# A change to a kernel

A Trainium2 kernel in Tile for eight cores. Each change is traced through the code before it is run; then its result is given, and at the end why.

## The inputs

From the reference program:

~~~python
kernel_name = 'mk_macaron_d2_jaxref_r8_dedac5'
~~~

The reference program's inputs, by name, type and shape, before any split over the cores:

~~~text
L0_attn_x: bfloat16 [16, 512, 128]
L0_attn_Wq: bfloat16 [128, 128]
L0_attn_Wk: bfloat16 [128, 32]
L0_attn_Wv: bfloat16 [128, 32]
L0_attn_Wo: bfloat16 [128, 128]
L0_ffn_Win: bfloat16 [128, 64]
L0_ffn_bin_: bfloat16 [64]
L0_ffn_W1: bfloat16 [64, 16]
L0_ffn_b1: bfloat16 [64, 16]
L0_ffn_W2: bfloat16 [64, 16]
L0_ffn_b2: bfloat16 [64]
L0_ffn_Wout: bfloat16 [64, 128]
L0_ffn_bout: bfloat16 [128]
L1_attn_W_toP: bfloat16 [128, 64]
L1_attn_W_U: bfloat16 [128, 64, 4]
L1_attn_W_F: bfloat16 [128, 64]
L1_attn_W_V: bfloat16 [64, 4]
L1_attn_W_lam: bfloat16 [64, 64]
L1_attn_B_mat: bfloat16 [64, 64]
L1_attn_C_mat: bfloat16 [64, 64]
L1_attn_W_fromP: bfloat16 [64, 128]
L1_ffn_gate_w: bfloat16 [8, 128]
L1_ffn_w1: bfloat16 [8, 128, 512]
L1_ffn_w2: bfloat16 [8, 512, 128]
~~~

## The kernel

This version passes the check below.

~~~python
import numpy as np
import concourse.bass as bass
from concourse import mybir
from concourse.kernels.custom_comms.mesh import tile_mesh_allgather_device
F32 = mybir.dt.float32
F16 = mybir.dt.float16
BF = mybir.dt.bfloat16
AF = mybir.ActivationFunctionType
OP = mybir.AluOpType
AX = mybir.AxisListType
P = 128
NB = 2
NT = 7
NIT = 6
def input_shard_spec():
    return {"L0_attn_x": (("core_a", "core_b", "hbm"), None, None)}
def _consts():
    p = np.arange(P)
    t = np.arange(512, dtype=np.float32)
    inv = 1.0 / 10000.0 ** (np.arange(4, dtype=np.float32) / 4.0)
    fr = t[None, :] * inv[(p % 8) % 4][:, None]
    ident = np.eye(P)
    upper = (p[:, None] < p[None, :]).astype(np.float32)
    ones = np.ones((P, P))
    iota1 = np.tile(np.repeat(np.arange(1, P + 1), 2)[None, :], (P, 1))
    h = np.concatenate([ident, upper, ones, iota1, np.cos(fr), np.sin(fr)], axis=1).astype(np.float16)
    hm = ((p[:, None] % 32) // 8 == np.arange(4)[None, :]).astype(np.float32)
    gm = (p[:, None] // 32 == np.arange(4)[None, :]).astype(np.float32)
    grid = np.concatenate(
        [np.repeat((np.arange(1, NT + 1) / 8.0 * 8.0 ** (-it)), 8) for it in range(NIT)]
    )
    f = np.concatenate([hm, np.full((P, 4), -0.5), gm, np.tile(grid[None, :], (P, 1))], axis=1).astype(np.float32)
    return h, f
def kernel(tc, ins, outs):
    nc = tc.nc
    out = outs[0]
    ch, cf = _consts()
    ch_d = nc.inline_tensor(ch, name="consth")
    cf_d = nc.inline_tensor(cf, name="constf")
    with (
        nc.allow_low_precision("fp16 operands"),
        tc.sbuf_pool(name="w", bufs=1) as wp,
        tc.sbuf_pool(name="wk", bufs=2) as wk,
        tc.psum_pool(name="big", bufs=2) as pbig,
        tc.psum_pool(name="acc", bufs=4) as pacc,
    ):
        X = [wp.tile([P, 4, P], F32, name=f"X{n}") for n in range(NB)]
        xin = [wp.tile([P, 4, P], BF, name=f"xin{n}") for n in range(NB)]
        for n in range(NB):
            nc.sync.dma_start(out=xin[n][:], in_=ins["L0_attn_x"][n].rearrange("(b p) d -> p b d", p=P))
        CH = wp.tile([P, ch.shape[1]], F16, name="CH")
        nc.sync.dma_start(out=CH[:], in_=ch_d[:, :])
        CF = wp.tile([P, cf.shape[1]], F32, name="CF")
        nc.sync.dma_start(out=CF[:], in_=cf_d[:, :])
        ident = CH[:, 0:128]
        upper = CH[:, 128:256]
        ones = CH[:, 256:384]
        iota2 = CH[:, 384:640]
        cosT = CH[:, 640:1152]
        sinT = CH[:, 1152:1664]
        hmask = CF[:, 0:4]
        mhalf = CF[:, 4:8]
        gmask = CF[:, 8:12]
        grid = [CF[:, 12 + 56 * it:12 + 56 * (it + 1)] for it in range(NIT)]
        def load(name, shape, src, eng=None):
            t = wp.tile(shape, BF, name=name)
            (eng or nc.sync).dma_start(out=t[:], in_=src)
            return t
        I = ins
        Win = load("Win", [P, 64], I["L0_ffn_Win"][:, :])
        W1b = load("W1b", [P, 1024], I["L0_ffn_W1"][:, :].flatten().partition_broadcast(P))
        W18 = load("W18", [8, P], I["L0_ffn_W1"][:, :].flatten().rearrange("(c p) -> c p", p=P))
        b18 = load("b18", [8, P], I["L0_ffn_b1"][:, :].flatten().rearrange("(c p) -> c p", p=P))
        W28 = load("W28", [8, P], I["L0_ffn_W2"][:, :].flatten().rearrange("(c p) -> c p", p=P))
        bin8 = load("bin8", [8, 8], I["L0_ffn_bin_"][:].rearrange("(c m) -> c m", m=8))
        b2c = load("b2c", [64, 1], I["L0_ffn_b2"][:].unsqueeze(1))
        Wout = load("Wout", [64, P], I["L0_ffn_Wout"][:, :])
        bout = load("bout", [1, P], I["L0_ffn_bout"][:].unsqueeze(0))
        WoutR = wp.tile([P, 8, P], BF, name="WoutR")
        for m in range(8):
            nc.sync.dma_start(
                out=WoutR[16 * m:16 * m + 16, :, :],
                in_=I["L0_ffn_Wout"][:, :].rearrange("(c m) d -> m c d", m=8)[m:m + 1].broadcast_to([16, 8, P]),
            )
        Wq = load("Wq", [P, 16, 8], I["L0_attn_Wq"][:, :].rearrange("d (h e) -> d h e", e=8))
        Wk = load("Wk", [P, 4, 8], I["L0_attn_Wk"][:, :].rearrange("d (h e) -> d h e", e=8))
        Wv = load("Wv", [P, 32], I["L0_attn_Wv"][:, :])
        Wo = load("Wo", [P, P], I["L0_attn_Wo"][:, :])
        gw = load("gw", [8, P], I["L1_ffn_gate_w"][:, :])
        WtoP = load("WtoP", [P, 64], I["L1_attn_W_toP"][:, :])
        WU = load("WU", [P, 64, 4], I["L1_attn_W_U"][:, :, :])
        WVb = load("WVb", [P, 64, 4], I["L1_attn_W_V"][:, :].flatten().partition_broadcast(P).rearrange("p (a b) -> p a b", b=4))
        Wlam = wp.tile([P, 64], BF, name="Wlam")
        nc.sync.dma_start(out=Wlam[64:128, :], in_=I["L1_attn_W_lam"][:, :])
        Bm = load("Bm", [64, 64], I["L1_attn_B_mat"][:, :])
        Cm = load("Cm", [64, 64], I["L1_attn_C_mat"][:, :])
        Wfp = load("Wfp", [64, P], I["L1_attn_W_fromP"][:, :])
        w1 = wp.tile([P, 8, 512], BF, name="w1")
        w2 = wp.tile([P, 32, P], BF, name="w2")
        for g in range(4):
            nc.sync.dma_start(out=w1[:, 2 * g:2 * g + 2, :], in_=I["L1_ffn_w1"][2 * g:2 * g + 2].rearrange("e d f -> d e f"))
        for g in range(4):
            nc.sync.dma_start(out=w2[:, 8 * g:8 * g + 8, :], in_=I["L1_ffn_w2"][2 * g:2 * g + 2].rearrange("e (t p) d -> p (e t) d", p=P))
        for n in range(NB):
            nc.vector.tensor_copy(out=X[n][:], in_=xin[n][:])
        A = wp.tile([P, 64, 16], F16, name="A")
        nc.vector.tensor_tensor(out=A[:], in0=Win[:].unsqueeze(2).broadcast_to([P, 64, 16]),
                                in1=W1b[:].rearrange("p (m h) -> p m h", h=16), op=OP.mult)
        bias8 = wp.tile([8, 2, P], F32, name="bias8")
        nc.vector.tensor_tensor(out=bias8[:, 0, :].rearrange("p (m h) -> p m h", h=16),
                                in0=bin8[:].unsqueeze(2).broadcast_to([8, 8, 16]),
                                in1=W18[:].rearrange("p (m h) -> p m h", h=16), op=OP.mult)
        nc.vector.tensor_tensor(out=bias8[:, 0, :], in0=bias8[:, 0, :], in1=b18[:], op=OP.add)
        nc.vector.tensor_scalar(out=bias8[:, 1, :], in0=W28[:], scalar1=0.5, scalar2=None, op0=OP.mult)
        i32f = wp.tile([8, 8], F32, name="i32f")
        nc.vector.tensor_copy(out=i32f[:], in_=ident[0:8, 0:8])
        pb = pacc.tile([P, 16], F32, name="pb", tag="acc")
        nc.tensor.transpose(pb[:, 0:8], bias8[:, 0, :], i32f[:])
        nc.tensor.transpose(pb[:, 8:16], bias8[:, 1, :], i32f[:])
        fcol = wp.tile([P, 16], F32, name="fcol")
        nc.vector.tensor_copy(out=fcol[:], in_=pb[:])
        W2o = wp.tile([P, 8, P], F16, name="W2o")
        for c in range(8):
            nc.vector.tensor_scalar(out=W2o[:, c, :], in0=WoutR[:, c, :], scalar1=fcol[:, 8 + c:9 + c], scalar2=None, op0=OP.mult)
        pr = pacc.tile([1, P], F32, name="pr", tag="acc")
        nc.tensor.matmul(pr[:], lhsT=b2c[:], rhs=Wout[:], start=True, stop=True)
        brow = wp.tile([1, 4, P], F16, name="brow")
        brf = wp.tile([1, P], F32, name="brf")
        nc.vector.tensor_tensor(out=brf[:], in0=pr[:], in1=bout[:], op=OP.add)
        nc.vector.tensor_scalar(out=brow[:], in0=brf[:].unsqueeze(1).broadcast_to([1, 4, P]), scalar1=0.5, scalar2=None, op0=OP.mult)
        Wqr = wp.tile([P, 16, 8], BF, name="Wqr")
        nc.gpsimd.tensor_scalar(out=Wqr[:, :, 0:4], in0=Wq[:, :, 4:8], scalar1=-1.0, scalar2=None, op0=OP.mult)
        nc.gpsimd.tensor_copy(out=Wqr[:, :, 4:8], in_=Wq[:, :, 0:4])
        Wkp = wp.tile([P, 4, 4, 8], BF, name="Wkp")
        nc.gpsimd.tensor_copy(out=Wkp[:], in_=Wk[:].unsqueeze(2).broadcast_to([P, 4, 4, 8]))
        Wkr = wp.tile([P, 16, 8], BF, name="Wkr")
        Wkp16 = Wkp[:].rearrange("p a b c -> p (a b) c")
        nc.gpsimd.tensor_scalar(out=Wkr[:, :, 0:4], in0=Wkp16[:, :, 4:8], scalar1=-1.0, scalar2=None, op0=OP.mult)
        nc.gpsimd.tensor_copy(out=Wkr[:, :, 4:8], in_=Wkp16[:, :, 0:4])
        VA = [wp.tile([P, 4, 4, 9], F16, name=f"VA{n}") for n in range(NB)]
        for n in range(NB):
            nc.gpsimd.memset(VA[n][:, :, :, 8:9], 1.0)
        WtF = wp.tile([P, 2, 64], F16, name="WtF")
        tmpU = wp.tile([P, 64, 4], F32, name="tmpU")
        nc.gpsimd.tensor_tensor(out=tmpU[:], in0=WU[:], in1=WVb[:], op=OP.mult)
        sU = wp.tile([P, 64], F32, name="sU")
        nc.vector.tensor_reduce(out=sU[:], in_=tmpU[:], axis=AX.X, op=OP.add)
        nc.gpsimd.tensor_tensor(out=WtF[:, 0, :], in0=sU[:], in1=WtoP[:], op=OP.add)
        WF = load("WF", [P, 64], I["L1_attn_W_F"][:, :])
        nc.gpsimd.tensor_copy(out=WtF[:, 1, :], in_=WF[:])
        pl = pacc.tile([P, 1], F32, name="pl", tag="acc")
        nc.tensor.matmul(pl[64:128, :], lhsT=Wlam[64:128, :], rhs=ones[64:128, 0:1], start=True, stop=True)
        lamb = wp.tile([P, 1], F32, name="lamb")
        nc.vector.tensor_scalar(out=lamb[64:128, :], in0=pl[64:128, :], scalar1=0.25, scalar2=None, op0=OP.mult)
        identb = wp.tile([64, 64], BF, name="identb")
        nc.gpsimd.tensor_copy(out=identb[:], in_=ident[0:64, 0:64])
        pc = pacc.tile([64, 64], BF, name="pc", tag="acc")
        nc.tensor.transpose(pc[:], Cm[:], identb[:])
        CT = wp.tile([64, 64], BF, name="CT")
        nc.vector.tensor_copy(out=CT[:], in_=pc[:])
        pcf = pacc.tile([P, P], F32, name="pcf", tag="acc")
        nc.tensor.matmul(pcf[64:128, :], lhsT=CT[:], rhs=Wfp[:], start=True, stop=True)
        WH = wp.tile([P, P], F16, name="WH")
        nc.vector.tensor_copy(out=WH[64:128, :], in_=pcf[64:128, :])
        nc.gpsimd.tensor_copy(out=WH[0:64, :], in_=Wfp[:])
        pg = pacc.tile([P, 8], F32, name="pg", tag="acc")
        gwh = wp.tile([8, P], F16, name="gwh")
        nc.gpsimd.tensor_copy(out=gwh[:], in_=gw[:])
        pg2 = pacc.tile([P, 8], F16, name="pg2", tag="acc")
        nc.tensor.transpose(pg2[:], gwh[:], ident[0:8, 0:8])
        gT = wp.tile([P, 8], F16, name="gT")
        nc.vector.tensor_copy(out=gT[:], in_=pg2[:])
        def lnorm(n):
            st = wk.tile([P, 4, 6], F32, name="st")
            mv = wk.tile([P, 4, 2], F32, name="mv")
            for b in range(4):
                nc.vector.bn_stats(out=st[:, b, :], in_=X[n][:, b, :])
            for b in range(4):
                nc.vector.bn_aggr(out=mv[:, b, :], in_=st[:, b, :])
            ve = wk.tile([P, 4], F32, name="ve")
            rs = wk.tile([P, 4], F32, name="rs")
            nc.gpsimd.tensor_scalar(out=ve[:], in0=mv[:, :, 1], scalar1=1e-5, scalar2=None, op0=OP.add)
            nc.gpsimd.tensor_tensor(out=rs[:], in0=ve[:], in1=mhalf, op=OP.pow)
            xn = wk.tile([P, 4, P], F16, name="xn")
            for b in range(4):
                nc.vector.tensor_scalar(out=xn[:, b, :], in0=X[n][:, b, :], scalar1=mv[:, b, 0:1],
                                        scalar2=rs[:, b:b + 1], op0=OP.subtract, op1=OP.mult)
            pt = pacc.tile([P, 4, P], F16, name="pt", tag="acc")
            for b in range(4):
                nc.tensor.transpose(pt[:, b, :], xn[:, b, :], ident)
            xnT = wk.tile([P, 512], F16, name="xnT")
            nc.scalar.copy(out=xnT[:], in_=pt[:].rearrange("p b d -> p (b d)"))
            return xn, xnT
        def resid(n, acc):
            nc.vector.tensor_tensor(out=X[n][:], in0=acc[:], in1=X[n][:], op=OP.add)
        def ffn(n):
            xn, xnT = lnorm(n)
            Af = A[:].rearrange("p m h -> p (m h)")
            H = wk.tile([P, 8, 512], F16, name="H")
            for c2 in range(4):
                ph = pbig.tile([P, 2, 512], F32, name="ph", tag="big")
                for j in range(2):
                    c = 2 * c2 + j
                    nc.tensor.matmul(ph[:, j, :], lhsT=Af[:, c * P:(c + 1) * P], rhs=xnT[:], start=True, stop=True)
                    if j == 0:
                        nc.vector.tensor_scalar(out=H[:, c, :], in0=ph[:, j, :], scalar1=fcol[:, c:c + 1], scalar2=0.0,
                                                op0=OP.add, op1=OP.max)
                    else:
                        nc.scalar.activation(out=H[:, c, :], in_=ph[:, j, :], func=AF.Relu, bias=fcol[:, c:c + 1])
            po = pacc.tile([P, 4, P], F32, name="po", tag="acc")
            nc.tensor.matmul(po[:].rearrange("p b d -> p (b d)"), lhsT=ones[0:1, :], rhs=brow[:].rearrange("p b d -> p (b d)"),
                             start=True, stop=False, skip_group_check=True)
            for c in range(8):
                for b in range(4):
                    nc.tensor.matmul(po[:, b, :], lhsT=H[:, c, b * P:(b + 1) * P], rhs=W2o[:, c, :], start=False,
                                     stop=(c == 7 and b == 3), skip_group_check=True)
            resid(n, po)
        def attn(n):
            xn, xnT = lnorm(n)
            QK = []
            for nm, wa, wb in (("q", Wq, Wqr), ("k", Wkp, Wkr)):
                p0 = pbig.tile([P, 2, 512], F32, name="pq", tag="big")
                fl = (lambda t: t[:].rearrange("p a b -> p (a b)")) if nm == "q" else (lambda t: t[:].rearrange("p a b c -> p (a b c)"))
                nc.tensor.matmul(p0[:, 0, :], lhsT=fl(wa), rhs=xnT[:], start=True, stop=True)
                nc.tensor.matmul(p0[:, 1, :], lhsT=wb[:].rearrange("p a b -> p (a b)"), rhs=xnT[:], start=True, stop=True)
                t1 = wk.tile([P, 512], F32, name="t1")
                t2 = wk.tile([P, 512], F32, name="t2")
                nc.vector.tensor_tensor(out=t1[:], in0=p0[:, 0, :], in1=cosT, op=OP.mult)
                nc.vector.tensor_tensor(out=t2[:], in0=p0[:, 1, :], in1=sinT, op=OP.mult)
                r = wk.tile([P, 512], F16, name="r" + nm)
                nc.vector.tensor_tensor(out=r[:], in0=t1[:], in1=t2[:], op=OP.add)
                QK.append(r)
            qT, kT = QK
            KX = wk.tile([P, 4, 512], F16, name="KX")
            for i in range(4):
                nc.vector.tensor_scalar(out=KX[:, i, :], in0=kT[:], scalar1=hmask[:, i:i + 1], scalar2=None, op0=OP.mult)
            QG = wk.tile([P, 4, 512], F16, name="QG")
            for c in range(4):
                nc.vector.tensor_scalar(out=QG[:, c, :], in0=qT[:], scalar1=gmask[:, c:c + 1], scalar2=None, op0=OP.mult)
            pv = pacc.tile([P, 4, 32], F32, name="pv", tag="acc")
            for b in range(4):
                nc.tensor.matmul(pv[:, b, :], lhsT=xnT[:, b * P:(b + 1) * P], rhs=Wv[:], start=True, stop=True)
            nc.vector.tensor_copy(out=VA[n][:, :, :, 0:8], in_=pv[:].rearrange("p b (c e) -> p b c e", e=8))
            Y = [pacc.tile([P, 2, 16, 9], F32, name=f"Y{g}", tag="acc") for g in range(2)]
            started = [False, False]
            tiles = [[(0, 512)], [(1, 384)], [(2, 256), (3, 128)]]
            for i in range(4):
                for cp in range(2):
                    for tl in tiles:
                        ps = pbig.tile([P, 2, 512], F32, name="ps", tag="big")
                        tot = sum(w for _, w in tl)
                        for cc in range(2):
                            c = 2 * cp + cc
                            off = 0
                            for kb, w in tl:
                                nc.tensor.matmul(ps[:, cc, off:off + w], lhsT=KX[:, i, kb * P:(kb + 1) * P],
                                                 rhs=QG[:, c, kb * P:512], start=True, stop=True,
                                                 skip_group_check=True)
                                off += w
                        pe = wk.tile([P, 2, 512], BF, name="pe", bufs=4)
                        nc.scalar.activation(out=pe[:, :, 0:tot], in_=ps[:, :, 0:tot], func=AF.Exp, scale=8 ** -0.5)
                        off = 0
                        for kb, w in tl:
                            nc.gpsimd.affine_select(out=pe[:, :, off:off + P], in_=pe[:, :, off:off + P],
                                                    pattern=[[0, 2], [1, P]], compare_op=OP.is_ge, fill=0.0, base=0,
                                                    channel_multiplier=-1)
                            off += w
                        for cc in range(2):
                            c = 2 * cp + cc
                            h = 4 * c + i
                            off = 0
                            for kb, w in tl:
                                for qb in range(kb, 4):
                                    g, gq = divmod(qb, 2)
                                    nc.tensor.matmul(Y[g][:, gq, h, :], lhsT=pe[:, cc, off + (qb - kb) * P:off + (qb - kb + 1) * P],
                                                     rhs=VA[n][:, kb, c, :], start=not started[g], stop=False, skip_group_check=True)
                                    started[g] = True
                                off += w
            rec = wk.tile([P, 4, 16], F32, name="rec")
            yn = wk.tile([P, 4, 16, 8], F16, name="yn")
            for g in range(2):
                nc.vector.reciprocal(out=rec[:, 2 * g:2 * g + 2, :], in_=Y[g][:, :, :, 8])
                for gq in range(2):
                    b = 2 * g + gq
                    nc.vector.tensor_tensor(out=yn[:, b], in0=Y[g][:, gq, :, 0:8],
                                            in1=rec[:, b, :].unsqueeze(2).broadcast_to([P, 16, 8]), op=OP.mult)
            pt = pacc.tile([P, 4, P], F16, name="pt2", tag="acc")
            for b in range(4):
                nc.tensor.transpose(pt[:, b, :], yn[:, b].rearrange("p h e -> p (h e)"), ident)
            yT = wk.tile([P, 4, P], F16, name="yT")
            nc.vector.tensor_copy(out=yT[:], in_=pt[:])
            po = pacc.tile([P, 4, P], F32, name="po", tag="acc")
            for b in range(4):
                nc.tensor.matmul(po[:, b, :], lhsT=yT[:, b, :], rhs=Wo[:], start=True, stop=True, skip_group_check=True)
            resid(n, po)
        def scan(n):
            xn, xnT = lnorm(n)
            p0 = pacc.tile([P, 512], F32, name="ptf", tag="acc")
            nc.tensor.matmul(p0[:], lhsT=WtF[:].rearrange("p a b -> p (a b)"), rhs=xnT[:], start=True, stop=True)
            TS = wk.tile([P, 512], F16, name="TS")
            th = wk.tile([P, 512], F16, name="th")
            nc.vector.tensor_copy(out=TS[0:64, :], in_=p0[0:64, :])
            nc.scalar.activation(out=th[64:128, :], in_=p0[64:128, :], func=AF.Tanh, scale=0.5)
            pu = pbig.tile([P, 2, 512], F32, name="pu", tag="big")
            nc.tensor.matmul(pu[64:128, 0, :], lhsT=Wlam[64:128, :], rhs=th[64:128, :], start=True, stop=True)
            nc.tensor.matmul(pu[64:128, 1, :], lhsT=Bm[:], rhs=TS[0:64, :], start=True, stop=True)
            lam = wk.tile([P, 512], F32, name="lam")
            nc.scalar.activation(out=lam[64:128, :], in_=pu[64:128, 0, :], func=AF.Tanh, scale=0.25, bias=lamb[64:128, :])
            nc.vector.tensor_scalar(out=lam[64:128, :], in0=lam[64:128, :], scalar1=0.5, scalar2=0.5, op0=OP.mult, op1=OP.add)
            nc.vector.tensor_tensor_scan(out=TS[64:128, :], data0=lam[64:128, :], data1=pu[64:128, 1, :], initial=0.0,
                                         op0=OP.mult, op1=OP.add)
            po = pacc.tile([P, 4, P], F32, name="po", tag="acc")
            for b in range(4):
                nc.tensor.matmul(po[:, b, :], lhsT=TS[:, b * P:(b + 1) * P], rhs=WH[:], start=True, stop=True, skip_group_check=True)
            resid(n, po)
        def moe(n):
            xn, xnT = lnorm(n)
            pg = pacc.tile([P, 4, 8], F32, name="pgs", tag="acc")
            for b in range(4):
                nc.tensor.matmul(pg[:, b, :], lhsT=xnT[:, b * P:(b + 1) * P], rhs=gT[:], start=True, stop=True, skip_group_check=True)
            mx = wk.tile([P, 4], F32, name="mx")
            nc.vector.tensor_reduce(out=mx[:], in_=pg[:], axis=AX.X, op=OP.max)
            es = wk.tile([P, 4, 8], F32, name="es")
            nc.vector.tensor_tensor(out=es[:], in0=pg[:], in1=mx[:].unsqueeze(2).broadcast_to([P, 4, 8]), op=OP.subtract)
            nc.scalar.activation(out=es[:], in_=es[:], func=AF.Exp)
            sm = wk.tile([P, 4], F32, name="sm")
            nc.vector.tensor_reduce(out=sm[:], in_=es[:], axis=AX.X, op=OP.add)
            nc.vector.reciprocal(out=sm[:], in_=sm[:])
            pp = wk.tile([P, 4, 8], F32, name="pp")
            nc.vector.tensor_tensor(out=pp[:], in0=es[:], in1=sm[:].unsqueeze(2).broadcast_to([P, 4, 8]), op=OP.mult)
            p16 = wk.tile([P, 4, 8], F16, name="p16")
            nc.gpsimd.tensor_scalar(out=p16[:], in0=pp[:], scalar1=0.5, scalar2=None, op0=OP.mult)
            lo = wk.tile([P, 8], F32, name="lo")
            nc.vector.memset(lo[:], 0.0)
            for it in range(NIT):
                g3 = grid[it].rearrange("p (t e) -> p t e", e=8)
                if it == 0:
                    thr = g3
                else:
                    th_t = wk.tile([P, NT, 8], F32, name="thr")
                    nc.vector.tensor_tensor(out=th_t[:], in0=lo[:].unsqueeze(1).broadcast_to([P, NT, 8]), in1=g3, op=OP.add)
                    thr = th_t[:]
                cmp = wk.tile([P, 4, NT, 8], F16, name="cmp")
                for b in range(0, 1):
                    nc.vector.tensor_tensor(out=cmp[:], in0=pp[:].unsqueeze(2).broadcast_to([P, 4, NT, 8]),
                                            in1=thr.unsqueeze(1).broadcast_to([P, 4, NT, 8]), op=OP.is_ge)
                pcn = pacc.tile([P, NT, 8], F32, name="pcn", tag="acc")
                for b in range(4):
                    nc.tensor.matmul(pcn[:].rearrange("p t e -> p (t e)"), lhsT=ones, rhs=cmp[:, b].rearrange("p t e -> p (t e)"),
                                     start=(b == 0), stop=(b == 3))
                ge = wk.tile([P, NT, 8], F32, name="ge")
                nc.vector.tensor_scalar(out=ge[:], in0=pcn[:], scalar1=127.5, scalar2=8.0 ** (-it) / 8.0, op0=OP.is_ge, op1=OP.mult)
                dl = wk.tile([P, 8], F32, name="dl")
                nc.vector.tensor_reduce(out=dl[:], in_=ge[:].rearrange("p t e -> p e t"), axis=AX.X, op=OP.add)
                lo2 = wk.tile([P, 8], F32, name="lo")
                nc.vector.tensor_tensor(out=lo2[:], in0=lo[:], in1=dl[:], op=OP.add)
                lo = lo2
            m = wk.tile([P, 4, 8], F16, name="m")
            nc.vector.tensor_tensor(out=m[:], in0=pp[:], in1=lo[:].unsqueeze(1).broadcast_to([P, 4, 8]), op=OP.is_ge)
            mf = m[:].rearrange("p b e -> p (b e)")
            pcs = pacc.tile([P, 32], F32, name="pcs", tag="acc")
            nc.tensor.matmul(pcs[:], lhsT=upper, rhs=mf, start=True, stop=False, skip_group_check=True)
            for s in range(1, 4):
                nc.tensor.matmul(pcs[:, 8 * s:32], lhsT=ones, rhs=mf[:, 0:32 - 8 * s], start=False, stop=(s == 3), skip_group_check=True)
            slot = wk.tile([P, 32], F16, name="slot")
            nc.vector.scalar_tensor_tensor(out=slot[:], in0=pcs[:], scalar=1.0, in1=mf, op0=OP.add, op1=OP.mult)
            S = wk.tile([P, 4, 4, P, 2], F16, name="S", bufs=1)
            for b in range(4):
                nc.vector.tensor_tensor(out=S[:, b].rearrange("p q j k -> p q j k"),
                                        in0=iota2.rearrange("p (j k) -> p j k", k=2).unsqueeze(1).broadcast_to([P, 4, P, 2]),
                                        in1=slot[:, 8 * b:8 * b + 8].rearrange("p (q k) -> p q k", k=2).unsqueeze(2).broadcast_to([P, 4, P, 2]),
                                        op=OP.is_equal)
            px = pbig.tile([P, 2, 512], F32, name="px", tag="big")
            for b in range(4):
                for hf in range(2):
                    nc.tensor.matmul(px[:, hf, :], lhsT=xn[:, b, :], rhs=S[:, b, 2 * hf:2 * hf + 2].rearrange("p q j k -> p (q j k)"),
                                     start=(b == 0), stop=(b == 3))
            xs = wk.tile([P, 8, P], F16, name="xs")
            nc.vector.tensor_copy(out=xs[:, 0:4, :].rearrange("p (q k) j -> p q k j", k=2), in_=px[:, 0, :].rearrange("p (q j k) -> p q k j", k=2, j=P))
            nc.scalar.copy(out=xs[:, 4:8, :].rearrange("p (q k) j -> p q k j", k=2), in_=px[:, 1, :].rearrange("p (q j k) -> p q k j", k=2, j=P))
            pgs = pacc.tile([P, 8], F32, name="pgv", tag="acc")
            first = True
            for e in range(8):
                for b in range(4):
                    nc.tensor.matmul(pgs[:, e:e + 1], lhsT=S[:, b, e // 2, :, e % 2], rhs=p16[:, b, e:e + 1], start=first,
                                     stop=(b == 3), skip_group_check=True)
                    first = False
            gv = wk.tile([P, 8], F32, name="gv")
            nc.vector.tensor_copy(out=gv[:], in_=pgs[:])
            ST = wk.tile([P, 8, 512], F16, name="ST", bufs=1)
            for e in range(8):
                pst = pacc.tile([P, 512], F16, name="pst", tag="acc")
                for b in range(4):
                    nc.tensor.transpose(pst[:, b * P:(b + 1) * P], S[:, b, e // 2, :, e % 2], ident)
                if e % 2 == 0:
                    nc.vector.tensor_copy(out=ST[:, e, :], in_=pst[:])
                else:
                    nc.scalar.copy(out=ST[:, e, :], in_=pst[:])
            y = wk.tile([P, 8, P], F16, name="y")
            for e2 in range(4):
                ph = pbig.tile([P, 2, 512], F32, name="ph", tag="big")
                for j in range(2):
                    e = 2 * e2 + j
                    for ft in range(4):
                        nc.tensor.matmul(ph[:, j, ft * P:(ft + 1) * P], lhsT=w1[:, e, ft * P:(ft + 1) * P], rhs=xs[:, e, :],
                                         start=True, stop=True, skip_group_check=True)
                hT = wk.tile([P, 2, 512], F16, name="hT")
                nc.scalar.activation(out=hT[:], in_=ph[:], func=AF.Gelu)
                py = pacc.tile([P, 2, P], F32, name="py", tag="acc")
                for j in range(2):
                    e = 2 * e2 + j
                    for ft in range(4):
                        nc.tensor.matmul(py[:, j, :], lhsT=hT[:, j, ft * P:(ft + 1) * P], rhs=w2[:, 4 * e + ft, :],
                                         start=(ft == 0), stop=(ft == 3), skip_group_check=True)
                nc.vector.tensor_tensor(out=y[:, 2 * e2:2 * e2 + 2, :], in0=py[:],
                                        in1=gv[:, 2 * e2:2 * e2 + 2].unsqueeze(2).broadcast_to([P, 2, P]), op=OP.mult)
            po = pacc.tile([P, 4, P], F32, name="po", tag="acc")
            for b in range(4):
                for e in range(8):
                    nc.tensor.matmul(po[:, b, :], lhsT=ST[:, e, b * P:(b + 1) * P], rhs=y[:, e, :], start=(e == 0), stop=(e == 7),
                                     skip_group_check=True)
            return po
        def fin(n):
            po = moe(n)
            mine = wp.tile([P, 512], BF, name=f"mine{n}")
            nc.vector.tensor_tensor(out=mine[:].rearrange("p (b d) -> p b d", d=P), in0=po[:], in1=X[n][:], op=OP.add)
            every = wp.tile([P, 8, 512], BF, name=f"every{n}")
            tile_mesh_allgather_device(tc, every[:], mine[:], "R p f -> S p R f", replica_groups=[list(range(8))])
            ov = out[:, :, :].rearrange("(r n) (b p) d -> n p r b d", n=2, p=P)
            for r in range(8):
                nc.sync.dma_start(out=ov[n][:, r], in_=every[:, r, :].rearrange("p (b d) -> p b d", d=P))
        ffn(0)
        ffn(1)
        attn(0)
        ffn(0)
        resid(0, moe(0))
        attn(1)
        ffn(1)
        scan(0)
        fin(0)
        resid(1, moe(1))
        scan(1)
        fin(1)
~~~

## The check

Each version is built for the chip and then run in the instruction-level simulator with its race detector on. The run must end, and the outputs must be finite and agree with the reference within bounds. A version can fail by a data race, a semaphore race, a deadlock, NaN or inf, wrong values, a read of memory that it has not written, or a refusal by the build. The simulator fills memory that was never written with NaN and refuses most reads of bytes that still belong to an earlier tile. Tile gives a tile its slot at its first write; tiles of one tag take their slots in the order in which the code first writes them, while other ready work may be reordered; a deadlock over slots is found when the kernel is built.

## Change 1, to the kernel above

~~~diff
--- before.py
+++ after.py
@@ -40,10 +40,15 @@
     with (
         nc.allow_low_precision("fp16 operands"),
         tc.sbuf_pool(name="w", bufs=1) as wp,
-        tc.sbuf_pool(name="wk", bufs=2) as wk,
+        tc.sbuf_pool(name="wk0", bufs=1) as wk0,
+        tc.sbuf_pool(name="wk1", bufs=1) as wk1,
         tc.psum_pool(name="big", bufs=2) as pbig,
-        tc.psum_pool(name="acc", bufs=4) as pacc,
+        tc.psum_pool(name="acc0", bufs=2) as pacc0,
+        tc.psum_pool(name="acc1", bufs=2) as pacc1,
     ):
+        wks = [wk0, wk1]
+        paccs = [pacc0, pacc1]
+        pacc = pacc0
         X = [wp.tile([P, 4, P], F32, name=f"X{n}") for n in range(NB)]
         xin = [wp.tile([P, 4, P], BF, name=f"xin{n}") for n in range(NB)]
         for n in range(NB):
@@ -171,6 +176,7 @@
         gT = wp.tile([P, 8], F16, name="gT")
         nc.vector.tensor_copy(out=gT[:], in_=pg2[:])
         def lnorm(n):
+            wk, pacc = wks[n], paccs[n]
             st = wk.tile([P, 4, 6], F32, name="st")
             mv = wk.tile([P, 4, 2], F32, name="mv")
             for b in range(4):
@@ -194,19 +200,20 @@
         def resid(n, acc):
             nc.vector.tensor_tensor(out=X[n][:], in0=acc[:], in1=X[n][:], op=OP.add)
         def ffn(n):
+            wk, pacc = wks[n], paccs[n]
             xn, xnT = lnorm(n)
             Af = A[:].rearrange("p m h -> p (m h)")
             H = wk.tile([P, 8, 512], F16, name="H")
             for c2 in range(4):
-                ph = pbig.tile([P, 2, 512], F32, name="ph", tag="big")
                 for j in range(2):
+                    ph = pacc.tile([P, 512], F32, name="ph", tag="acc")
                     c = 2 * c2 + j
-                    nc.tensor.matmul(ph[:, j, :], lhsT=Af[:, c * P:(c + 1) * P], rhs=xnT[:], start=True, stop=True)
+                    nc.tensor.matmul(ph[:], lhsT=Af[:, c * P:(c + 1) * P], rhs=xnT[:], start=True, stop=True)
                     if j == 0:
-                        nc.vector.tensor_scalar(out=H[:, c, :], in0=ph[:, j, :], scalar1=fcol[:, c:c + 1], scalar2=0.0,
+                        nc.vector.tensor_scalar(out=H[:, c, :], in0=ph[:], scalar1=fcol[:, c:c + 1], scalar2=0.0,
                                                 op0=OP.add, op1=OP.max)
                     else:
-                        nc.scalar.activation(out=H[:, c, :], in_=ph[:, j, :], func=AF.Relu, bias=fcol[:, c:c + 1])
+                        nc.scalar.activation(out=H[:, c, :], in_=ph[:], func=AF.Relu, bias=fcol[:, c:c + 1])
             po = pacc.tile([P, 4, P], F32, name="po", tag="acc")
             nc.tensor.matmul(po[:].rearrange("p b d -> p (b d)"), lhsT=ones[0:1, :], rhs=brow[:].rearrange("p b d -> p (b d)"),
                              start=True, stop=False, skip_group_check=True)
@@ -216,17 +223,19 @@
                                      stop=(c == 7 and b == 3), skip_group_check=True)
             resid(n, po)
         def attn(n):
+            wk, pacc = wks[n], paccs[n]
             xn, xnT = lnorm(n)
             QK = []
             for nm, wa, wb in (("q", Wq, Wqr), ("k", Wkp, Wkr)):
-                p0 = pbig.tile([P, 2, 512], F32, name="pq", tag="big")
+                p0 = pacc.tile([P, 512], F32, name="pq", tag="acc")
+                p1 = pacc.tile([P, 512], F32, name="pq2", tag="acc")
                 fl = (lambda t: t[:].rearrange("p a b -> p (a b)")) if nm == "q" else (lambda t: t[:].rearrange("p a b c -> p (a b c)"))
-                nc.tensor.matmul(p0[:, 0, :], lhsT=fl(wa), rhs=xnT[:], start=True, stop=True)
-                nc.tensor.matmul(p0[:, 1, :], lhsT=wb[:].rearrange("p a b -> p (a b)"), rhs=xnT[:], start=True, stop=True)
+                nc.tensor.matmul(p0[:], lhsT=fl(wa), rhs=xnT[:], start=True, stop=True)
+                nc.tensor.matmul(p1[:], lhsT=wb[:].rearrange("p a b -> p (a b)"), rhs=xnT[:], start=True, stop=True)
                 t1 = wk.tile([P, 512], F32, name="t1")
                 t2 = wk.tile([P, 512], F32, name="t2")
-                nc.vector.tensor_tensor(out=t1[:], in0=p0[:, 0, :], in1=cosT, op=OP.mult)
-                nc.vector.tensor_tensor(out=t2[:], in0=p0[:, 1, :], in1=sinT, op=OP.mult)
+                nc.vector.tensor_tensor(out=t1[:], in0=p0[:], in1=cosT, op=OP.mult)
+                nc.vector.tensor_tensor(out=t2[:], in0=p1[:], in1=sinT, op=OP.mult)
                 r = wk.tile([P, 512], F16, name="r" + nm)
                 nc.vector.tensor_tensor(out=r[:], in0=t1[:], in1=t2[:], op=OP.add)
                 QK.append(r)
@@ -241,11 +250,13 @@
             for b in range(4):
                 nc.tensor.matmul(pv[:, b, :], lhsT=xnT[:, b * P:(b + 1) * P], rhs=Wv[:], start=True, stop=True)
             nc.vector.tensor_copy(out=VA[n][:, :, :, 0:8], in_=pv[:].rearrange("p b (c e) -> p b c e", e=8))
-            Y = [pacc.tile([P, 2, 16, 9], F32, name=f"Y{g}", tag="acc") for g in range(2)]
-            started = [False, False]
+            rec = wk.tile([P, 4, 16], F32, name="rec")
+            yn = wk.tile([P, 4, 4, 4, 8], F16, name="yn")
             tiles = [[(0, 512)], [(1, 384)], [(2, 256), (3, 128)]]
-            for i in range(4):
-                for cp in range(2):
+            for cp in range(2):
+                Y = pacc.tile([P, 4, 2, 4, 9], F32, name="Y", tag="acc")
+                started = False
+                for i in range(4):
                     for tl in tiles:
                         ps = pbig.tile([P, 2, 512], F32, name="ps", tag="big")
                         tot = sum(w for _, w in tl)
@@ -267,26 +278,20 @@
                             off += w
                         for cc in range(2):
                             c = 2 * cp + cc
-                            h = 4 * c + i
                             off = 0
                             for kb, w in tl:
                                 for qb in range(kb, 4):
-                                    g, gq = divmod(qb, 2)
-                                    nc.tensor.matmul(Y[g][:, gq, h, :], lhsT=pe[:, cc, off + (qb - kb) * P:off + (qb - kb + 1) * P],
-                                                     rhs=VA[n][:, kb, c, :], start=not started[g], stop=False, skip_group_check=True)
-                                    started[g] = True
+                                    nc.tensor.matmul(Y[:, qb, cc, i, :], lhsT=pe[:, cc, off + (qb - kb) * P:off + (qb - kb + 1) * P],
+                                                     rhs=VA[n][:, kb, c, :], start=not started, stop=False, skip_group_check=True)
+                                    started = True
                                 off += w
-            rec = wk.tile([P, 4, 16], F32, name="rec")
-            yn = wk.tile([P, 4, 16, 8], F16, name="yn")
-            for g in range(2):
-                nc.vector.reciprocal(out=rec[:, 2 * g:2 * g + 2, :], in_=Y[g][:, :, :, 8])
-                for gq in range(2):
-                    b = 2 * g + gq
-                    nc.vector.tensor_tensor(out=yn[:, b], in0=Y[g][:, gq, :, 0:8],
-                                            in1=rec[:, b, :].unsqueeze(2).broadcast_to([P, 16, 8]), op=OP.mult)
+                nc.vector.reciprocal(out=rec[:, :, 8 * cp:8 * cp + 8].rearrange("p b (c i) -> p b c i", i=4), in_=Y[:, :, :, :, 8])
+                for b in range(4):
+                    nc.vector.tensor_tensor(out=yn[:, b, 2 * cp:2 * cp + 2], in0=Y[:, b, :, :, 0:8],
+                                            in1=rec[:, b, 8 * cp:8 * cp + 8].rearrange("p (c i) -> p c i", i=4).unsqueeze(3).broadcast_to([P, 2, 4, 8]), op=OP.mult)
             pt = pacc.tile([P, 4, P], F16, name="pt2", tag="acc")
             for b in range(4):
-                nc.tensor.transpose(pt[:, b, :], yn[:, b].rearrange("p h e -> p (h e)"), ident)
+                nc.tensor.transpose(pt[:, b, :], yn[:, b].rearrange("p c i e -> p (c i e)"), ident)
             yT = wk.tile([P, 4, P], F16, name="yT")
             nc.vector.tensor_copy(out=yT[:], in_=pt[:])
             po = pacc.tile([P, 4, P], F32, name="po", tag="acc")
@@ -294,6 +299,7 @@
                 nc.tensor.matmul(po[:, b, :], lhsT=yT[:, b, :], rhs=Wo[:], start=True, stop=True, skip_group_check=True)
             resid(n, po)
         def scan(n):
+            wk, pacc = wks[n], paccs[n]
             xn, xnT = lnorm(n)
             p0 = pacc.tile([P, 512], F32, name="ptf", tag="acc")
             nc.tensor.matmul(p0[:], lhsT=WtF[:].rearrange("p a b -> p (a b)"), rhs=xnT[:], start=True, stop=True)
@@ -301,19 +307,21 @@
             th = wk.tile([P, 512], F16, name="th")
             nc.vector.tensor_copy(out=TS[0:64, :], in_=p0[0:64, :])
             nc.scalar.activation(out=th[64:128, :], in_=p0[64:128, :], func=AF.Tanh, scale=0.5)
-            pu = pbig.tile([P, 2, 512], F32, name="pu", tag="big")
-            nc.tensor.matmul(pu[64:128, 0, :], lhsT=Wlam[64:128, :], rhs=th[64:128, :], start=True, stop=True)
-            nc.tensor.matmul(pu[64:128, 1, :], lhsT=Bm[:], rhs=TS[0:64, :], start=True, stop=True)
+            pl = pacc.tile([P, 512], F32, name="pl", tag="acc")
+            pu = pacc.tile([P, 512], F32, name="pu", tag="acc")
+            nc.tensor.matmul(pl[64:128, :], lhsT=Wlam[64:128, :], rhs=th[64:128, :], start=True, stop=True)
+            nc.tensor.matmul(pu[64:128, :], lhsT=Bm[:], rhs=TS[0:64, :], start=True, stop=True)
             lam = wk.tile([P, 512], F32, name="lam")
-            nc.scalar.activation(out=lam[64:128, :], in_=pu[64:128, 0, :], func=AF.Tanh, scale=0.25, bias=lamb[64:128, :])
+            nc.scalar.activation(out=lam[64:128, :], in_=pl[64:128, :], func=AF.Tanh, scale=0.25, bias=lamb[64:128, :])
             nc.vector.tensor_scalar(out=lam[64:128, :], in0=lam[64:128, :], scalar1=0.5, scalar2=0.5, op0=OP.mult, op1=OP.add)
-            nc.vector.tensor_tensor_scan(out=TS[64:128, :], data0=lam[64:128, :], data1=pu[64:128, 1, :], initial=0.0,
+            nc.vector.tensor_tensor_scan(out=TS[64:128, :], data0=lam[64:128, :], data1=pu[64:128, :], initial=0.0,
                                          op0=OP.mult, op1=OP.add)
             po = pacc.tile([P, 4, P], F32, name="po", tag="acc")
             for b in range(4):
                 nc.tensor.matmul(po[:, b, :], lhsT=TS[:, b * P:(b + 1) * P], rhs=WH[:], start=True, stop=True, skip_group_check=True)
             resid(n, po)
         def moe(n):
+            wk, pacc = wks[n], paccs[n]
             xn, xnT = lnorm(n)
             pg = pacc.tile([P, 4, 8], F32, name="pgs", tag="acc")
             for b in range(4):
@@ -370,14 +378,18 @@
                                         in0=iota2.rearrange("p (j k) -> p j k", k=2).unsqueeze(1).broadcast_to([P, 4, P, 2]),
                                         in1=slot[:, 8 * b:8 * b + 8].rearrange("p (q k) -> p q k", k=2).unsqueeze(2).broadcast_to([P, 4, P, 2]),
                                         op=OP.is_equal)
-            px = pbig.tile([P, 2, 512], F32, name="px", tag="big")
-            for b in range(4):
-                for hf in range(2):
-                    nc.tensor.matmul(px[:, hf, :], lhsT=xn[:, b, :], rhs=S[:, b, 2 * hf:2 * hf + 2].rearrange("p q j k -> p (q j k)"),
+            xs = wk.tile([P, 8, P], F16, name="xs")
+            for hf in range(2):
+                px = pacc.tile([P, 512], F32, name="px", tag="acc")
+                for b in range(4):
+                    nc.tensor.matmul(px[:], lhsT=xn[:, b, :], rhs=S[:, b, 2 * hf:2 * hf + 2].rearrange("p q j k -> p (q j k)"),
                                      start=(b == 0), stop=(b == 3))
-            xs = wk.tile([P, 8, P], F16, name="xs")
-            nc.vector.tensor_copy(out=xs[:, 0:4, :].rearrange("p (q k) j -> p q k j", k=2), in_=px[:, 0, :].rearrange("p (q j k) -> p q k j", k=2, j=P))
-            nc.scalar.copy(out=xs[:, 4:8, :].rearrange("p (q k) j -> p q k j", k=2), in_=px[:, 1, :].rearrange("p (q j k) -> p q k j", k=2, j=P))
+                xo = xs[:, 4 * hf:4 * hf + 4, :].rearrange("p (q k) j -> p q k j", k=2)
+                xi = px[:].rearrange("p (q j k) -> p q k j", k=2, j=P)
+                if hf == 0:
+                    nc.vector.tensor_copy(out=xo, in_=xi)
+                else:
+                    nc.scalar.copy(out=xo, in_=xi)
             pgs = pacc.tile([P, 8], F32, name="pgv", tag="acc")
             first = True
             for e in range(8):
@@ -388,32 +400,29 @@
             gv = wk.tile([P, 8], F32, name="gv")
             nc.vector.tensor_copy(out=gv[:], in_=pgs[:])
             ST = wk.tile([P, 8, 512], F16, name="ST", bufs=1)
+            for e2 in range(4):
+                pst = pacc.tile([P, 2, 512], F16, name="pst", tag="acc")
+                for j in range(2):
+                    for b in range(4):
+                        nc.tensor.transpose(pst[:, j, b * P:(b + 1) * P], S[:, b, e2, :, j], ident)
+                nc.vector.tensor_copy(out=ST[:, 2 * e2:2 * e2 + 2, :], in_=pst[:])
+            y = wk.tile([P, 8, P], F16, name="y")
+            hT = wk.tile([P, 8, 512], F16, name="hT")
             for e in range(8):
-                pst = pacc.tile([P, 512], F16, name="pst", tag="acc")
-                for b in range(4):
-                    nc.tensor.transpose(pst[:, b * P:(b + 1) * P], S[:, b, e // 2, :, e % 2], ident)
-                if e % 2 == 0:
-                    nc.vector.tensor_copy(out=ST[:, e, :], in_=pst[:])
-                else:
-                    nc.scalar.copy(out=ST[:, e, :], in_=pst[:])
-            y = wk.tile([P, 8, P], F16, name="y")
-            for e2 in range(4):
-                ph = pbig.tile([P, 2, 512], F32, name="ph", tag="big")
-                for j in range(2):
-                    e = 2 * e2 + j
+                ph = pacc.tile([P, 512], F32, name="ph", tag="acc")
+                for ft in range(4):
+                    nc.tensor.matmul(ph[:, ft * P:(ft + 1) * P], lhsT=w1[:, e, ft * P:(ft + 1) * P], rhs=xs[:, e, :],
+                                     start=True, stop=True, skip_group_check=True)
+                nc.scalar.activation(out=hT[:, e, :], in_=ph[:], func=AF.Gelu)
+            for e4 in range(2):
+                py = pacc.tile([P, 4, P], F32, name="py", tag="acc")
+                for j in range(4):
+                    e = 4 * e4 + j
                     for ft in range(4):
-                        nc.tensor.matmul(ph[:, j, ft * P:(ft + 1) * P], lhsT=w1[:, e, ft * P:(ft + 1) * P], rhs=xs[:, e, :],
-                                         start=True, stop=True, skip_group_check=True)
-                hT = wk.tile([P, 2, 512], F16, name="hT")
-                nc.scalar.activation(out=hT[:], in_=ph[:], func=AF.Gelu)
-                py = pacc.tile([P, 2, P], F32, name="py", tag="acc")
-                for j in range(2):
-                    e = 2 * e2 + j
-                    for ft in range(4):
-                        nc.tensor.matmul(py[:, j, :], lhsT=hT[:, j, ft * P:(ft + 1) * P], rhs=w2[:, 4 * e + ft, :],
+                        nc.tensor.matmul(py[:, j, :], lhsT=hT[:, e, ft * P:(ft + 1) * P], rhs=w2[:, 4 * e + ft, :],
                                          start=(ft == 0), stop=(ft == 3), skip_group_check=True)
-                nc.vector.tensor_tensor(out=y[:, 2 * e2:2 * e2 + 2, :], in0=py[:],
-                                        in1=gv[:, 2 * e2:2 * e2 + 2].unsqueeze(2).broadcast_to([P, 2, P]), op=OP.mult)
+                nc.vector.tensor_tensor(out=y[:, 4 * e4:4 * e4 + 4, :], in0=py[:],
+                                        in1=gv[:, 4 * e4:4 * e4 + 4].unsqueeze(2).broadcast_to([P, 4, P]), op=OP.mult)
             po = pacc.tile([P, 4, P], F32, name="po", tag="acc")
             for b in range(4):
                 for e in range(8):
~~~

### Trace

1. Hunks in order.
- Pools: `wk` with `bufs=2` becomes `wk0` and `wk1` with `bufs=1`. `acc` with 4 slots becomes `acc0` and `acc1` with 2 each. The preamble uses `pacc = pacc0`.
- `lnorm`, `ffn`, `attn`, `scan` and `moe` each bind `wk, pacc = wks[n], paccs[n]`.
- `ffn`: `ph` becomes a one-bank tile of tag `acc`, one per `j`.
- `attn`: `pq` is split into `p0` and `p1`. `Y` becomes one tile per `cp`, shape `[P,4,2,4,9]`. `yn` becomes `[P,4,4,4,8]`, and the loops are reordered to `cp` outside `i`.
- `scan`: `pu` is split into `pl` and `pu`.
- `moe`: `px` is made per `hf`, `pst` is `[P,2,512]`, `hT` holds eight experts, `ph` is made per expert, and `py` covers four experts.

2. PSUM space. `big` holds 2 tiles of `[P,2,512]` F32, two banks each, so 4 banks. `acc0` and `acc1` hold 2 banks each. The total is 8, which is what the PSUM page of the Trainium skill gives per partition. The widest `acc` tile is 2048 bytes: `[P,512]` F32, or `pst` at 2·512·2. `Y` is 288 F32, or 1152 bytes. PSUM fits.

3. SBUF space, in bytes per partition. One wk pool:
- `lnorm` tiles 160+1024+1024, `H` 8192, `t1` and `t2` 4096, `rq` and `rk` 2048, `KX` and `QG` 8192, `pe` 8192, `rec`/`yn`/`yT` 2304: 35232.
- `TS`, `th`, `lam` 4096: 39328. The small moe tiles add 1440: 40768.
- `S` 8192, `xs` and `gv` 2080, `ST` 8192, `y` 2048, `hT` 8192: 69472.

Two such pools take 138944. The `w` pool comes to about 64438, with `w1` and `w2` 16384 and the two `every` tiles 16384. The sum is near 203400, against roughly 208 KiB (212992) usable. About 9 KiB remain before small padding, so the listed tiles fit. The allgather helper's own allocations are not printed.

4. Preamble with two `acc0` slots. `pb` is written, then copied to `fcol`. `pr` is read into `brf`, `pl` into `lamb`, `pc` into `CT`, `pcf` into `WH`, and `pg2` into `gT`. Each has one reader that needs no later `acc` tile. `pg` is never written, so it takes no slot. No cycle here.

5. `ffn` slots. `pt` is freed by `nc.scalar.copy(out=xnT[:]...`. The eight `ph` tiles rotate over 2 slots, each freed by its relu. `po` is then written and needs only `H`. No cycle.

6. `attn` slots. `p0` and `p1` for q take both slots and are freed by the `t1` and `t2` products. The k pair then waits only on those. `pv` is freed by the `VA` copy. `Y` for `cp=0` and `Y` for `cp=1` can use both slots. `pt2` needs `yn`, which needs both `Y` reads, and no `Y` waits on `pt2`. `ps` stays in `big` with 2 slots. With one buffer, `t1` and `t2` for k wait for the q sum, which reads them into `rq`. `rq` and `rk` have different names. All of these release.

7. `Y` bits and indices. `start=not started` is true once per `cp`. That write clears the bank's written bits, and the later columns overwrite first and then accumulate. `(qb, cc, i)` is a distinct 9-column block. `rec` column 8·cp+4·cc+i equals 4c+i, which was `h` before. `yn` in `(c i e)` order gives the same 128 columns. The values are preserved.

8. `scan` slots. `ptf` is read into `TS` and `th`. `pl` takes the second slot once `th` is ready. `pu` takes the slot `ptf` leaves. `po` follows. The scan reads one PSUM tensor, `pu`, beside SBUF `lam`, which is legal. `lam` is rewritten in place, one tile.

9. `moe`, later part. `px` for each half is freed by its copy to `xs`. The `pst` copies cover expert pairs 2·e2 and 2·e2+1, matching `S[:, b, e2, :, j]`. `hT` is filled for eight experts before `py`. `py` covers four experts with `gv[:, 4 * e4:4 * e4 + 4]`. PSUM groups in `py` run one `j` to its end before the next, so their `start` flags do not damage finished sums. This part closes.

10. `moe`, threshold loop with `bufs=1`. Is any tile of one tag live while its successor is written? `thr`, `cmp`, `ge` and `dl` are read by an instruction that does not write their own successor, so each can be released. `lo` differs. `lo = wk.tile([P, 8], F32, name="lo")` is filled by memset. Inside the loop stands `lo2 = wk.tile([P, 8], F32, name="lo")`, and neither call gives `bufs`, so the pool's 1 applies. The first write of `lo2` is `nc.vector.tensor_tensor(out=lo2[:], in0=lo[:], in1=dl[:], op=OP.add)`.

11. Run by hand.
- it=0: `lo` holds the only slot. `lo2` needs that slot for its first write, so the write waits for the release of `lo`. That release depends on every access to `lo`, and the add itself reads `lo`. The add therefore waits on itself.
- it=1 and it=5 would repeat this with the previous `lo2`.

If the tag went by the Python variable, `lo` and `lo2` would differ at it=0. At it=1, however, `in0` is the it=0 `lo2` tile and the output is another `lo2` tile of the same tag, which gives the same cycle. Under the old `bufs=2` the pair alternated between two slots.

12. Could reordering rescue it? The read and the write are in one instruction, so no order can release the input first. The first call that meets this is `resid(0, moe(0))` on `wk0`, and `moe(1)` on `wk1` has the same shape. Nothing in the diff gives `lo` its own `bufs`, unlike `pe` with `bufs=4`.

13. Weighing. PSUM and SBUF fit on the listed sums, and the reordered attention and moe arithmetic stays consistent. The `lo`/`lo2` self-wait is certain on every schedule and is met while slots are assigned in the build, before any simulated data. The forecast is a slot deadlock at the `lo2` add.

Verdict before the run: it deadlocks (chance of passing: 3 in 100).

### Result

The version deadlocked.

~~~text
concourse.bass_interp.DeadlockException: Deadlock detected!
Tile lo_987 (needed by I-988, InstTensorTensor from kernel.py::364) is waiting for a slot of tag 'lo' (without tag= or offset=, a tile's tag is its name) of pool 'wk0' (bufs=1); all of that tag's slots are held by lo_974.
Tile lo_2265 (needed by I-2266, InstTensorTensor from kernel.py::364) is waiting for a slot of tag 'lo' (without tag= or offset=, a tile's tag is its name) of pool 'wk1' (bufs=1); all of that tag's slots are held by lo_2252.
If the tiles on a line above must be live at the same time, raise bufs= for their tag or give some of them another tag.
Core 0, ins I-990, InstTensorTensor from kernel.py::349 deadlocked waiting for instruction I-988, InstTensorTensor from kernel.py::364 to complete in instruction I-990
Core 0, ins I-992, InstTensorTensor from kernel.py::353 deadlocked waiting for instruction I-990, InstTensorTensor from kernel.py::349 to complete in instruction I-992
Core 0, ins I-994, InstMatmult from kernel.py::357 deadlocked waiting for instruction I-992, InstTensorTensor from kernel.py::353 to complete in instruction I-994
Core 0, ins I-995, InstMatmult from kernel.py::357 deadlocked waiting for instruction I-992, InstTensorTensor from kernel.py::353 to complete in instruction I-995
Core 0, ins I-995, InstMatmult from kernel.py::357 deadlocked waiting for instruction I-994, InstMatmult from kernel.py::357 to start in instruction I-995
Core 0, ins I-996, InstMatmult from kernel.py::357 deadlocked waiting for instruction I-995, InstMatmult from kernel.py::357 to start in instruction I-996
Core 0, ins I-999, InstTensorScalarPtr from kernel.py::360 deadlocked waiting for instruction I-9
~~~

## Trying a fix

Steps 10 to 12 found this. `lo_987`, needed by I-988 at line 364, is the `lo2` tile, and `lo_974` holds the only slot of tag `lo` in `wk0`; `lo_2265` and `lo_2252` repeat it in `wk1`. The tag needs two slots.

~~~diff
--- before.py
+++ after.py
@@ -339,5 +339,5 @@
             p16 = wk.tile([P, 4, 8], F16, name="p16")
             nc.gpsimd.tensor_scalar(out=p16[:], in0=pp[:], scalar1=0.5, scalar2=None, op0=OP.mult)
-            lo = wk.tile([P, 8], F32, name="lo")
+            lo = wk.tile([P, 8], F32, name="lo", bufs=2)
             nc.vector.memset(lo[:], 0.0)
             for it in range(NIT):
@@ -361,5 +361,5 @@
                 dl = wk.tile([P, 8], F32, name="dl")
                 nc.vector.tensor_reduce(out=dl[:], in_=ge[:].rearrange("p t e -> p e t"), axis=AX.X, op=OP.add)
-                lo2 = wk.tile([P, 8], F32, name="lo")
+                lo2 = wk.tile([P, 8], F32, name="lo", bufs=2)
                 nc.vector.tensor_tensor(out=lo2[:], in0=lo[:], in1=dl[:], op=OP.add)
                 lo = lo2
~~~

With two slots the add reads the old `lo` and writes the new one, and the old tile is released before the next round writes. The cost is 32 bytes per partition in each of `wk0` and `wk1`, small beside the roughly 9 KiB counted as left. The other one-slot tags and the two-slot PSUM pools show no such wait. A value or space fault hidden by the deadlock is the remaining risk, and looks small. Chance of passing: 91 in 100.

The patched version passed the check.

The pass confirms that two slots for tag `lo` cure the fault and that no second fault lay behind it for this check; the patched version was not run on a chip. It adds no order and keeps the whole of the change. What it gives up is 32 bytes per partition in each of the two pools. The two edits were tested together, so neither is proven alone.

## Why change 1 failed

A slot comes back only after every access to its tile, so an instruction that reads one tile and first writes another of the same tag needs two slots for that tag. This follows from the language's release rule, and the message adds that a tile without `tag=` or `offset=` takes its name as its tag. Before the change, `bufs=2` on the single `wk` pool gave input and output different slots.

On a chip. The build stops while the instructions are being ordered, so no program exists and nothing reaches a chip.

The trace in hindsight. The forecast was right, and by the real cause. Steps 10 to 12 decided it, and they hold. Step 11's alternative about Python variable naming is settled by the message: the tag is the tile's name.

Recounted: one wk pool comes to 39328+1440+8192+2080+8192+2048+8192 = 69472 bytes, doubled 138944; PSUM takes 4+2+2 = 8 banks; `Y` is 288 F32, or 1152 bytes.

Step 3 gave the `w` total without its full list and left the allgather helper open. The deadlock message speaks only of slots, but the patched version keeps every tile of the change, takes 32 bytes more in each wk pool and passed. So the space suffices, helper included, though the pass does not confirm the exact sum.

To carry over. When a pool's `bufs` drops to 1, look, in loops and outside them, for an instruction that reads one tile while first-writing another of the same tag, or for a tile that is still to be used after that first write and whose use waits on it; without `tag=` or `offset=`, that tag is the `name=` string where `name=` is given, whatever the Python variables are called.
